# A change to a kernel

A Trainium2 kernel in raw Bass. Each change is traced through the code before it is run; then its result is given, and at the end why.

## The inputs

From the reference program:

~~~python
kernel_name = 'mk_adaln_d1_jaxref_r4_b88a9c'
~~~

The reference program's inputs, by name, type and shape:

~~~text
L0_attn_x: float32 [8, 512, 256]
L0_attn_in_proj_w: float32 [1024, 256]
L0_attn_conv_w: float32 [512, 4]
L0_attn_conv_b: float32 [512]
L0_attn_x_proj_w: float32 [48, 512]
L0_attn_dt_proj_w: float32 [512, 16]
L0_attn_dt_proj_b: float32 [512]
L0_attn_A_log: float32 [512, 16]
L0_attn_D: float32 [512]
L0_attn_out_proj_w: float32 [256, 512]
L0_attn_ln1_w: float32 [256]
L0_attn_ln1_b: float32 [256]
L0_attn_ffn_w1: float32 [512, 256]
L0_attn_ffn_b1: float32 [512]
L0_attn_ffn_w2: float32 [256, 512]
L0_attn_ffn_b2: float32 [256]
L0_attn_ln2_w: float32 [256]
L0_attn_ln2_b: float32 [256]
L0_ffn_gate_w: float32 [256, 8]
L0_ffn_gate_b: float32 [8]
L0_ffn_w1: float32 [8, 256, 1024]
L0_ffn_b1: float32 [8, 1024]
L0_ffn_w2: float32 [8, 1024, 256]
L0_ffn_b2: float32 [8, 256]
L0_c: float32 [8, 256]
L0_wmod: float32 [256, 1536]
~~~

## The kernel

This version passes the check below. Parts that the changes do not touch are left out, as marked.

~~~python
import concourse.bass as bass
from concourse import mybir
from contextlib import ExitStack
B, L, DM = 8, 512, 256
DI, DS, DC, DTR = 512, 16, 4, 16
NE, FF = 8, 1024
P = 128
TT = L // P
FT = DM // P
JT = DI // P
UNITS = JT * DS
SLOT = 2
NSLOT = UNITS // SLOT
PAIRS = UNITS // 2
NBX = 3
NHC = 4
# ... lines 17 to 26 stand in the diff
U32 = mybir.dt.uint32
I32 = mybir.dt.int32
ALU = mybir.AluOpType
ACT = mybir.ActivationFunctionType
AX = mybir.AxisListType
def wait(engine, sem, value):
    if isinstance(value, int) and value <= 0:
        return
    engine.wait_ge(sem, value)
def wait_apart(engine, sem, value, long_done):
    if not isinstance(value, int):
        value = engine.to_reg(value)
    engine.wait_ge(long_done, 1)
    wait(engine, sem, value)
class Ordered:
    def __init__(self, engine, sem, n):
        self.engine, self.sem, self.n, self.at = engine, sem, n, 0
# ... lines 44 to 46 left out
    def settle(self, seq):
        wait(self.engine, self.sem, seq * self.n + self.at)
    def settle_apart(self, seq, long_done):
        wait_apart(self.engine, self.sem, seq * self.n + self.at, long_done)
# ... lines 51 to 58 stand in the diff
            return ctx.enter_context(nc.sbuf_tensor(name, shape, dt))
        def sem(name):
            return ctx.enter_context(nc.semaphore(name))
        w_in = sb("w_in", [P, FT, 2 * DI])
# ... lines 63 to 72 left out
        f1_b = sb("f1_b", [P, JT])
        ln1_w = sb("ln1_w", [P, FT])
        ln1_b = sb("ln1_b", [P, FT])
        a_neg = sb("a_neg", [P, JT, DS])
# ... lines 77 to 84 stand in the diff
        h_t = sb("h_t", [P, FT, L])
        h_res = sb("h_res", [P, FT, L])
        xs = sb("xs", [P, 2, JT, L])
        zs = sb("zs", [P, JT, L])
        x_dbl = sb("x_dbl", [DTR + 2 * DS, L])
        soft = sb("soft", [P, L])
# ... lines 91 to 102 left out
        x1 = sb("x1", [P, TT, DM])
        h3 = sb("h3", [P, TT, RW])
# ... lines 105 to 127 left out
        cond_t = flat_b[:, 3072:3072 + FT * B].rearrange("p (k b) -> p k b", k=FT)
        mod8 = flat_b[0:B, 3328:3328 + 6 * DM].rearrange("p (k n) -> p k n", k=6)
        row8 = flat_b[0:B, 4864:4864 + 5 * DM].rearrange("p (k n) -> p k n", k=5)
        ln2w8 = flat_b[0:B, 6144:6144 + DM]
        ln2b8 = flat_b[0:B, 6400:6400 + DM]
        mag8 = flat_b[0:B, 6656:6656 + 2 * DM].rearrange("p (k n) -> p k n", k=2)
# ... lines 134 to 141 stand in the diff
        bp = [ctx.enter_context(nc.psum_tensor(f"bp{i}", [P, L], F32)) for i in range(2)]
        loaded = sem("loaded")
        rows_stored = sem("rows_stored")
        inits_stored = sem("inits_stored")
        x_loaded = sem("x_loaded")
        res_loaded = sem("res_loaded")
        bc_stored = sem("bc_stored")
        bc_loaded = [sem(f"bc_loaded{g}") for g in range(4)]
        x1_stored = sem("x1_stored")
# ... lines 151 to 205 left out
        slots_ready = sem("slots_ready")
# ... lines 207 to 211 left out
        pp_own = sem("pp_own")
# ... lines 213 to 215 left out
        def program(engine, prelude, front, gates, back, scan, last_front=None):
# ... lines 217 to 233 left out
        def _(sp):
            def prelude():
                for dst, src in (
# ... lines 237 to 254 left out
                    (gate_b[:, :], t["gate_b"]),
                    (ln2w8, t["ln2_w"].to_broadcast([B, DM])),
                    (ln2b8, t["ln2_b"].to_broadcast([B, DM])),
                    (ident[:, :], t["ident"]),
# ... lines 259 to 277 stand in the diff
            def store_bc(s):
                sp.wait_ge(xdbl_ready, s + 1)
                sp.dma_start(d["bc"], x_dbl[DTR:DTR + 2 * DS, :]).then_inc(bc_stored, 16)
                sp.wait_ge(bc_stored, 16 * (s + 1))
            def load_bc(g):
                def step(s):
                    wait(sp, hc_ready, s * UNITS - (UNITS - (JT - 1) * DS - 4 * (g + 1)))
                    n = slice(4 * g, 4 * g + 4)
                    for dst, at in ((b_bc, 0), (c_bc, DS)):
                        src = d["bc"][at + 4 * g:at + 4 * g + 4, :].unsqueeze(0).to_broadcast([P, 4, L])
                        sp.dma_start(dst[:, n, :], src).then_inc(bc_loaded[g], 16)
                return step
            def load_res(s):
                wait(sp, x1_stored, 16 * s)
                wait(sp, n3_ready, s)
# ... lines 293 to 302 stand in the diff
                    gates={}, back={2: [load_res], 20: [store_x1]}, scan=lambda s, n: None)
            sp.wait_ge(x1_stored, 16 * B)
        @block.gpsimd
        def _(pool):
            own = Ordered(pool, p_own, 3)
# ... lines 308 to 314 stand in the diff
                last.then_inc(pool_set, 1)
            def softplus(j):
                def step(s):
                    par = s % 2
                    pool.wait_ge(log_ready, s * JT + j + 1)
                    pool.wait_ge(relu_ready, s * JT + j + 1)
                    wait(pool, exp_done, (s - 1) * UNITS + (j + 1) * DS)
                    nc.gpsimd.tensor_tensor(dt[:, j, :], relu_dt[:, :], soft[:, :], ALU.add).then_inc(dt_ready, 1)
                    pool.wait_ge(dt_ready, s * JT + j + 1)
                    nc.gpsimd.tensor_tensor(u[:, j, :], dt[:, j, :], xs[:, par, j, :], ALU.mult).then_inc(u_ready, 1)
                return step
            def copy_res(s):
                wait(pool, out_full, s)
                wait_apart(pool, h_ready, FT * (s + 1), pool_set)
                nc.gpsimd.tensor_copy(h_res[:, :, :], h_t[:, :, :]).then_inc(res_copied, 1)
            def gate_y(j):
                def step(s):
                    pool.wait_ge(y_read, JT * s + j + 1)
                    pool.wait_ge(z_ready, s + 1)
                    nc.gpsimd.tensor_tensor(yg[:, j, :], yg[:, j, :], zs[:, j, :], ALU.mult).then_inc(y_gated, 1)
                return step
            def row(k):
                return mod_row[:, k, :].unsqueeze(1).to_broadcast([P, TT, DM])
            def residual(s):
                pool.wait_ge(n2_ready, s + 1)
                pool.wait_ge(res_loaded, 32 * (s + 1))
# ... lines 341 to 344 left out
                nc.gpsimd.tensor_tensor(x1[:, :, :], norm[:, :, :], x1[:, :, :], ALU.add).then_inc(x1_ready, 1)
            def modulate(s):
# ... lines 347 to 349 left out
                wait(pool, scattered, 16 * 2 * TT * s)
                nc.gpsimd.tensor_tensor(h3[:, :, 0:DM], norm[:, :, :], row(3), ALU.add).then_inc(h3_ready, 1)
                own.finish()
            def scatter(s):
                wait_apart(pool, slots_ready, s + 1, pool_set)
# ... lines 355 to 359 left out
            def products(s, n):
# ... lines 361 to 366 left out
                wait(pool, scan_done, UNITS * s + back_to)
                nc.gpsimd.tensor_tensor(bx[:, q % NBX, :, :], u[:, j, :].unsqueeze(1).to_broadcast([P, 2, L]),
                                        b_bc[:, st:st + 2, :], ALU.mult).then_inc(bx_ready, 1)
            program(pool, prelude,
                    front={26: [softplus(0)]},
                    gates={2: [softplus(1)], 4: [softplus(2)], 6: [softplus(3)], 8: [copy_res],
# ... lines 373 to 375 left out
            pool.wait_ge(scattered, 16 * 2 * TT * B)
        @block.scalar
        def _(act):
            def prelude():
# ... lines 380 to 385 left out
                nc.scalar.activation(a_neg[:, :, :], a_neg[:, :, :], ACT.Identity, scale=-1.0,
                                     bias=zero_bias[:, 0:1]).then_inc(a_ready, 1)
                act.wait_ge(a_ready, 2)
            def guess(sem_in, n_in, k_in, sem_out, lnv_, rstd_):
                def step(s):
                    act.wait_ge(sem_in, n_in * s + k_in)
                    nc.scalar.activation(rstd_, lnv_, ACT.Ln, bias=zero_bias[:, 0:1]).then_inc(sem_out, 1)
                    act.wait_ge(sem_out, 2 * (n_in * s + k_in) - 1)
                    nc.scalar.activation(rstd_, rstd_, ACT.Exp, scale=-0.5, bias=zero_bias[:, 0:1]).then_inc(sem_out, 1)
                return step
            def hidden(s):
# ... lines 397 to 400 left out
                for f in range(FT):
                    nc.scalar.activation(h_t[:, f, :], fp[f][:, :], ACT.Identity, scale=mod_now[:, 2 + f:3 + f],
                                         bias=mod_now[:, f:f + 1]).then_inc(h_ready, 1)
            def tap(j):
                def step(s):
                    if j == 0:
                        wait(act, u_ready, JT * (s - 1))
                        wait(act, y_read, JT * (s - 1))
                    wait_apart(act, xin_full, JT * s + j + 1, consts_set)
                    nc.scalar.activation(xs[:, s % 2, j, :], fp[j % 2][:, :], ACT.Identity,
                                         scale=conv_w[:, j, DC - 1:DC], bias=conv_b[:, j:j + 1]).then_inc(tap_last, 1)
# ... lines 412 to 421 left out
            def copy_z(j):
                def step(s):
                    act.wait_ge(zin_full, JT * s + j + 1)
                    if j == 0:
                        wait(act, y_gated, JT * s)
                    nc.scalar.activation(zs[:, j, :], fp[(1, 1, 1, 0)[j]][:, :], ACT.Identity,
                                         bias=zero_bias[:, 0:1]).then_inc(z_copied, 1)
                return step
            def copy_xdbl(s):
# ... lines 431 to 433 left out
                nc.scalar.activation(x_dbl[:, :], fp[0][0:DTR + 2 * DS, :], ACT.Identity,
                                     bias=zero_bias[0:DTR + 2 * DS, 0:1]).then_inc(xdbl_ready, 1)
            def softlog(j):
                def step(s):
                    act.wait_ge(dt_full, JT * s + j + 1)
                    wait(act, dt_ready, JT * s + j)
                    nc.scalar.activation(soft[:, :], fp[(1, 0, 0, 0)[j]][:, :], ACT.Abs,
                                         bias=dt_b[:, j:j + 1]).then_inc(abs_taken, 1)
                    act.wait_ge(abs_taken, JT * s + j + 1)
                    nc.scalar.activation(soft[:, :], soft[:, :], ACT.Exp, scale=-1.0,
                                         bias=zero_bias[:, 0:1]).then_inc(a_own, 1)
                    act.wait_ge(a_own, JT * s + j + 1)
                    nc.scalar.activation(soft[:, :], soft[:, :], ACT.Ln, bias=ones[:, 0:1]).then_inc(log_ready, 1)
                return step
            def hidden2(s):
                act.wait_ge(n1t_full, s + 1)
                wait(act, logits_full, s)
                for f in range(FT):
                    nc.scalar.activation(h2_t[:, f, :], bp[f][:, :], ACT.Identity, scale=ln1_w[:, f:f + 1],
                                         bias=ln1_b[:, f:f + 1]).then_inc(h2_ready, 1)
            def copy_f1(j):
                def step(s):
                    act.wait_ge(f1_full, JT * s + j + 1)
                    if j == 0:
                        wait(act, f2_full, s)
                    nc.scalar.activation(f1[:, j, :], bp[j % 2][:, :], ACT.Identity,
                                         bias=f1_b[:, j:j + 1]).then_inc(f1_copied, 1)
                return step
            def copy_h3(s):
                act.wait_ge(h3t_full, s + 1)
                for f in range(FT):
                    nc.scalar.activation(h2_t[:, f, :], bp[f][:, :], ACT.Identity,
                                         bias=zero_bias[:, 0:1]).then_inc(h3t_ready, 1)
# ... lines 467 to 475 left out
            program(act, prelude,
# ... lines 477 to 479 left out
                    gates={1: [softlog(1)], 2: [copy_z(0)], 3: [softlog(2)], 4: [copy_z(1)],
# ... lines 481 to 487 left out
        def _(pe):
# ... lines 489 to 517 left out
            def x_in(j):
                def step(s):
                    pe.wait_ge(h_ready, FT * (s + 1))
                    if j >= 2:
                        pe.wait_ge(conv_done, JT * s + j - 1)
                    in_proj(fp[j % 2][:, :], j * P).then_inc(xin_full, 1)
                return step
            def z_in(j):
                def step(s):
                    if j == 0:
                        pe.wait_ge(relu_ready, JT * s + 1)
                    elif j == 3:
                        pe.wait_ge(relu_ready, JT * s + JT)
                    else:
                        pe.wait_ge(z_copied, JT * s + j)
                    in_proj(fp[(1, 1, 1, 0)[j]][:, :], DI + j * P).then_inc(zin_full, 1)
# ... lines 534 to 540 left out
            def dt_proj(j):
                def step(s):
                    pe.wait_ge(xdbl_ready, s + 1)
                    if j >= 2:
                        pe.wait_ge(relu_ready, JT * s + j)
                    nc.tensor.matmul(fp[(1, 0, 0, 0)[j]][:, :], w_dt[:, j * P:(j + 1) * P], x_dbl[0:DTR, :],
                                     start=True, stop=True).then_inc(dt_full, 1)
# ... lines 548 to 563 left out
            def ffn1(j):
                def step(s):
                    pe.wait_ge(h2_ready, FT * (s + 1))
                    if j >= 2:
                        pe.wait_ge(f1_copied, JT * s + j - 1)
                    for f in range(FT):
                        last = nc.tensor.matmul(bp[j % 2][:, :], w_f1[:, f, j * P:(j + 1) * P], h2_t[:, f, :],
                                                start=(f == 0), stop=(f == FT - 1))
                    last.then_inc(f1_full, 1)
# ... lines 573 to 584 left out
            def turn_h3(s):
                pe.wait_ge(h3_ready, s + 1)
                transposes(h3, bp).then_inc(h3t_full, 1)
            def gate(s):
                pe.wait_ge(h3t_ready, FT * (s + 1))
# ... lines 590 to 596 left out
            def rank(s):
# ... lines 598 to 600 left out
                nc.tensor.matmul(bp[1][:, TT * NE:2 * TT * NE], ones[:, :], m, start=True, stop=True).then_inc(rank_full, 1)
            def state_sum(s, n):
                for k in range(n * SLOT, (n + 1) * SLOT):
                    j, st = divmod(k, DS)
                    if st == 0:
                        wait(pe, y_read, JT * s + j)
# ... lines 607 to 612 left out
            program(pe, prelude_all,
                    front={11: [turn_x], 13: [x_in(0)], 14: [x_in(1)], 16: [x_in(2)], 17: [x_in(3)],
                           22: [x_proj], 24: [dt_proj(0)]},
                    gates={0: [dt_proj(1)], 1: [z_in(0)], 2: [dt_proj(2)], 3: [z_in(1)], 4: [dt_proj(3)],
# ... lines 617 to 621 left out
        def _(dve):
# ... lines 623 to 626 left out
            def link(ins):
                pre[0] += 1
                ins.then_inc(v0_own, 1)
                dve.wait_ge(v0_own, pre[0])
# ... lines 631 to 636 stand in the diff
                for k in range(3):
                    link(nc.vector.tensor_copy(mod8[:, 2 * k:2 * k + 2, :].rearrange("p k n -> p (k n)"), ss[k][0:B, :]))
                nc.vector.tensor_copy(mod_col[:, 0:2, :].rearrange("p k b -> p (k b)"),
                                      ysum[:, 0:2 * B]).then_inc(mod_copied, 1)
                nc.vector.tensor_scalar(mod_col[:, 2:4, :].rearrange("p k b -> p (k b)"), ysum[:, 2 * B:4 * B],
                                        1.0, None, ALU.add).then_inc(mod_copied, 1)
# ... lines 643 to 654 left out
                nc.vector.tensor_copy(row8[:, 4, :], mag8[:, 1, :]).then_inc(rows_ready, 1)
            def row_stats(s, o, src, eps, var_sem, bufs):
# ... lines 657 to 665 left out
                nc.vector.tensor_scalar(lnv_[:, :], mv_[:, :, 1], eps, None, ALU.add).then_inc(var_sem, 1)
            def row_norm(s, o, src, dst, log_sem, log_at, ready, bufs):
# ... lines 668 to 686 left out
            def norm_x(s):
                row_norm(s, own_front, lambda q: xrow[:, q, :], lambda q: xrow[:, q, :],
                         ln0_log, 2 * (s + 1), x_normed, front_bufs)
                wait(dve, h_ready, FT * s)
                nc.vector.tensor_copy(mod_now[:, :], mod_col[:, :, s]).then_inc(mod_copied, 1)
                own_front.finish()
            def conv(j):
                def step(s):
                    dve.wait_ge(tap_last, JT * s + j + 1)
                    for k in range(1, DC):
                        dst = xs[:, s % 2, j, k:L]
                        ins = nc.vector.scalar_tensor_tensor(dst, fp[j % 2][:, 0:L - k], conv_w[:, j, DC - 1 - k:DC - k],
                                                             dst, ALU.mult, ALU.add)
                        if k < DC - 1:
                            ins.then_inc(tap_own, 1)
                            dve.wait_ge(tap_own, (JT * s + j) * (DC - 2) + k)
                        else:
                            ins.then_inc(conv_done, 1)
                return step
            def relu(j):
                def step(s):
                    dve.wait_ge(abs_taken, JT * s + j + 1)
                    wait(dve, dt_ready, JT * s + j)
                    nc.vector.tensor_scalar(relu_dt[:, :], fp[(1, 0, 0, 0)[j]][:, :], dt_b[:, j:j + 1], 0.0,
                                            ALU.add, ALU.max).then_inc(relu_ready, 1)
                return step
            def read_y(j):
                def step(s):
                    dve.wait_ge(y_summed, UNITS * s + (j + 1) * DS)
                    if j == 0:
                        wait(dve, out_full, s)
                    nc.vector.scalar_tensor_tensor(yg[:, j, :], xs[:, s % 2, j, :], d_skip[:, j:j + 1], ysum[:, :],
                                                   ALU.mult, ALU.add).then_inc(y_read, 1)
# ... lines 720 to 725 left out
            def norm1(s):
                wait(dve, h3_ready, s)
                row_norm(s, own, half, lambda q: norm[:, q, :], ln_log, 6 * s + 2, n1_ready, back_bufs)
            def leaky(s):
                dve.wait_ge(f1_copied, JT * (s + 1))
                nc.vector.scalar_tensor_tensor(f1[:, :, :], f1[:, :, :], SLOPE, f1[:, :, :],
                                               ALU.mult, ALU.max).then_inc(f1_ready, 1)
# ... lines 733 to 743 left out
            def top2(s):
# ... lines 745 to 761 left out
                nc.vector.tensor_tensor(picks[:, :, :], pick1[:, :, :], pick2[:, :, :], ALU.add).then_inc(picks_ready, 1)
            def slots(s):
                dve.wait_ge(rank_full, s + 1)
                wait(dve, scattered, 16 * 2 * TT * s)
# ... lines 766 to 770 left out
                for q in range(TT):
                    nc.vector.tensor_tensor(slot_f[:, q, :], slot_f[:, q, :], count[:, :], ALU.add)
                    own.done(nc.vector.tensor_tensor(count[:, :], count[:, :], of_tile[:, q, :], ALU.add))
                    own.settle(s)
                for k, pick in enumerate((pick1, pick2)):
                    own.done(nc.vector.tensor_tensor(prod[:, :, :], slot_f[:, :, :], pick[:, :, :], ALU.mult))
# ... lines 777 to 786 stand in the diff
                if k % 2 == 0:
                    dve.wait_ge(bx_ready, PAIRS * s + k // 2 + 1)
                bank = ss[k % NSS][:, :]
                nc.vector.tensor_tensor_scan(bank, bank, bx[:, (k // 2) % NBX, k % 2, :], 0.0,
                                             ALU.mult, ALU.add).then_inc(scan_done, 1)
            def times_c(k, s):
# ... lines 793 to 795 left out
                wait(dve, y_summed, UNITS * s + k + 1 - NHC)
                nc.vector.tensor_tensor(hc[:, k % NHC, :], ss[k % NSS][:, :], c_bc[:, k % DS, :],
                                        ALU.mult).then_inc(hc_ready, 1)
# ... lines 799 to 805 left out
            program(dve, prelude,
                    front={6: [stats_x], 9: [norm_x], 15: [conv(0)], 16: [conv(1)], 18: [conv(2)], 19: [conv(3)], 25: [relu(0)]},
                    gates={1: [relu(1)], 3: [relu(2)], 5: [relu(3)], 8: [read_y(0)], 16: [read_y(1)], 24: [read_y(2)]},
                    back={0: [read_y(3)], 4: [stats1], 7: [norm1], 14: [leaky], 16: [stats2], 18: [norm2],
# ... lines 810 to 816 stand in the diff
    ctx = ExitStack()
    with ctx:
        def sb(name, shape, dt=F32):
            return ctx.enter_context(nc.sbuf_tensor(name, shape, dt))
        def ps(name):
            return ctx.enter_context(nc.psum_tensor(name, [P, 512], F32))
        def sem(name):
            return ctx.enter_context(nc.semaphore(name))
# ... lines 825 to 831 left out
        origin = sb("origin", [1, NE])
        owned = sb("owned", [1, NTILE, NE])
        under = sb("under", [1, NTILE, NE])
# ... lines 835 to 852 stand in the diff
        consts_in = sem("consts_in")
# ... lines 854 to 943 stand in the diff
                    for m in (2 * c, 2 * c + 1):
# ... lines 945 to 955 stand in the diff
                pe.wait_ge(rows_in[par], 16 * (i + 1))
                wait(pe, rows_t_ready, j - 1)
                for f in range(FT):
                    for k in range(RB):
                        last = nc.tensor.transpose(turn[par][:, f * ROWS + k * P:f * ROWS + (k + 1) * P],
                                                   rows[par][:, k, f * P:(f + 1) * P], ident[:, :])
# ... lines 962 to 968 stand in the diff
                        for f in range(FT):
                            last = nc.tensor.matmul(up[c][:, (m % 2) * ROWS:(m % 2 + 1) * ROWS],
                                                    w1[par][:, f, m * P:(m + 1) * P], rows_t[par][:, f, :],
# ... lines 972 to 978 stand in the diff
                    for m in range(MT):
# ... lines 980 to 998 stand in the diff
            def link(ins):
                n[0] += 1
                ins.then_inc(tab_own, 1)
                dve.wait_ge(tab_own, n[0])
            dve.wait_ge(consts_in, 48)
# ... lines 1004 to 1020 left out
            link(nc.vector.tensor_tensor(under[:, :, :], owned[:, :, :], per_tile(e_iota8[0:1, :]), ALU.mult))
            link(nc.vector.tensor_reduce(tab_f[:, NTILE:2 * NTILE], under[:, :, :], AX.X, ALU.add))
            link(nc.vector.tensor_scalar(row_f[:, 2, :], tile_no[:, :], float(ROWS), -float(IDLE_ROW),
                                         ALU.mult, ALU.add))
            link(nc.vector.tensor_tensor(row_f[:, 2, :], row_f[:, 2, :], row_f[:, 0, :], ALU.mult))
            link(nc.vector.scalar_tensor_tensor(tab_f[:, 0:NTILE], row_f[:, 2, :], float(IDLE_ROW), row_f[:, 1, :],
# ... lines 1027 to 1077 stand in the diff
    import concourse.bacc as bacc
    from concourse.bass_utils import run_bass_kernel_spmd
    a = {k: np.asarray(v) for k, v in inputs.items()}
    m = {k[len("L0_attn_"):]: v for k, v in a.items() if k.startswith("L0_attn_")}
# ... lines 1082 to 1108 left out
~~~

## The check

Each version is built for the chip and then run in the instruction-level simulator with its race detector on. The run must end, and the outputs must be finite and agree with the reference within bounds. A version can fail by a data race, a semaphore race, a deadlock, NaN or inf, wrong values, a read of memory that it has not written, or a refusal by the build. The simulator fills memory that was never written with NaN and refuses most reads of bytes that still belong to an earlier tile.

## Change 1, to the kernel above

~~~diff
--- before.py
+++ after.py
@@ -17,10 +17,9 @@
 NSS = 3
 ROWS = 256
 CAP = B * L + ROWS
-NTILE = 2 * B * L // ROWS + NE
+NTILE = (2 * B * L + NE * (ROWS - 1)) // ROWS
 IDLE_ROW = NE * CAP
-DUMP = B * L
-RW = DM + 1
+RW = DM + 2
 LN_EPS_OUT, LN_EPS_IN = 1e-5, 1e-12
 SLOPE = 0.01
 F32 = mybir.dt.float32
@@ -51,8 +50,9 @@
     def finish(self):
         assert self.at == self.n, (self.at, self.n)
         self.at = 0
-def scan_program(nc, t, d, keep):
-    ident, ones, e_iota8, e_base, count = (keep[k] for k in ("ident", "ones", "e_iota8", "e_base", "count"))
+def scan_program(nc, t, d, out, keep):
+    ident, ones, zero_bias, e_iota8, e_base, count = (
+        keep[k] for k in ("ident", "ones", "zero_bias", "e_iota8", "e_base", "count"))
     ctx = ExitStack()
     with ctx:
         def sb(name, shape, dt=F32):
@@ -77,8 +77,7 @@
         f2_b = sb("f2_b", [1, DM])
         gate_b = sb("gate_b", [1, NE])
         before = sb("before", [P, P])
-        zero_bias = sb("zero_bias", [P, 1])
-        token_no = sb("token_no", [P, TT])
+        token_no = sb("token_no", [P, 2, TT])
         mod_col = sb("mod_col", [P, 4, B])
         mod_now = sb("mod_now", [P, 4])
         xrow = sb("xrow", [P, TT, DM])
@@ -134,8 +133,7 @@
         sgn8 = flat_b[0:B, 7168:7168 + 2 * DM].rearrange("p (k n) -> p k n", k=2)
         flat_c = c_bc[:, :, :].rearrange("p n l -> p (n l)")
         pad_rows = flat_c[:, 0:2 * RW].rearrange("p (k n) -> p k n", k=2)
-        pad_no = flat_c[:, 1024:1025]
-        zeros = flat_c[:, 2048:2048 + DM]
+        pad_no = flat_c[:, 1024:1026]
         ss = [ctx.enter_context(nc.psum_tensor(f"ss{i}", [P, L], F32)) for i in range(NSS)]
         ysum = ctx.enter_context(nc.psum_tensor("ysum", [P, L], F32))
         fp = [ctx.enter_context(nc.psum_tensor(f"fp{i}", [P, L], F32)) for i in range(2)]
@@ -259,19 +257,19 @@
                     (before[:, :], t["before"]),
                     (e_base[:, :], t["e_base"].to_broadcast([P, NE])),
                     (e_iota8[:, :], t["e_iota"].to_broadcast([P, NE])),
-                    (token_no[:, :], t["token_no"]),
+                    (token_no[:, 0, :], t["token_no"]),
                 ):
                     sp.dma_start(dst, src).then_inc(loaded, 16)
                 sp.wait_ge(rows_ready, 1)
-                sp.dma_start(d["mod_rows"], row8).then_inc(rows_stored, 16)
-                sp.wait_ge(rows_stored, 16)
+                sp.dma_start(d["mod_rows"], row8[:, 0:4, :]).then_inc(rows_stored, 16)
+                sp.dma_start(d["gate_rows"][0:B, :], row8[:, 4, :]).then_inc(rows_stored, 16)
                 sp.wait_ge(pool_set, 1)
-                zsrc = zeros.unsqueeze(1).to_broadcast([P, (DUMP + P) // P, DM])
-                sp.dma_start(d["acc"].rearrange("(k p) n -> p k n", p=P), zsrc).then_inc(inits_stored, 16)
+                sp.dma_start(d["gate_rows"][B:B + 1, :], pad_rows[0:1, 0, 0:DM]).then_inc(rows_stored, 16)
+                sp.wait_ge(rows_stored, 48)
                 sp.dma_start(d["region"][IDLE_ROW:IDLE_ROW + ROWS, :].rearrange("(k p) n -> p k n", p=P),
                              pad_rows).then_inc(inits_stored, 16)
                 sp.dma_start(d["pads"], pad_rows).then_inc(inits_stored, 16)
-                sp.wait_ge(inits_stored, 48)
+                sp.wait_ge(inits_stored, 32)
             def load_x(s):
                 wait(sp, x_normed, s)
                 sp.dma_start(xrow[:, :, :], t["x"][s, :, :].rearrange("(k p) n -> p k n", p=P)).then_inc(x_loaded, 16)
@@ -293,10 +291,10 @@
                 wait(sp, h3_ready, s)
                 sp.dma_start(x1[:, :, :], t["x"][s, :, :].rearrange("(k p) n -> p k n", p=P)).then_inc(res_loaded, 16)
                 sp.dma_start(mod_row[:, :, :],
-                             d["mod_rows"][bass.ds(s, 1), 0:4, :].to_broadcast([P, 4, DM])).then_inc(res_loaded, 16)
+                             d["mod_rows"][bass.ds(s, 1), :, :].to_broadcast([P, 4, DM])).then_inc(res_loaded, 16)
             def store_x1(s):
                 sp.wait_ge(x1_ready, s + 1)
-                sp.dma_start(d["x1"][s, :, :].rearrange("(k p) n -> p k n", p=P), x1[:, :, :]).then_inc(x1_stored, 16)
+                sp.dma_start(out[s, :, :].rearrange("(k p) n -> p k n", p=P), x1[:, :, :]).then_inc(x1_stored, 16)
             program(sp, prelude,
                     front={0: [load_x], 24: [store_bc], 26: [load_bc(0)], 27: [load_bc(1)],
                            29: [load_bc(2)], 31: [load_bc(3)]},
@@ -308,7 +306,8 @@
             def prelude():
                 nc.gpsimd.memset(flat_c[:, 0:4096], 0.0).then_inc(pp_own, 1)
                 pool.wait_ge(pp_own, 1)
-                nc.gpsimd.iota(pad_no.bitcast(U32), [[0, 1]], base=DUMP, channel_multiplier=1).then_inc(pp_own, 1)
+                nc.gpsimd.iota(pad_no[:, 0:1].bitcast(U32), [[0, 1]], base=0, channel_multiplier=1)
+                nc.gpsimd.iota(pad_no[:, 1:2].bitcast(U32), [[0, 1]], base=B, channel_multiplier=0).then_inc(pp_own, 1)
                 pool.wait_ge(pp_own, 2)
                 for k in range(2):
                     last = nc.gpsimd.tensor_copy(pad_rows[:, k, DM:RW].bitcast(U32), pad_no.bitcast(U32))
@@ -631,6 +630,7 @@
             def prelude():
                 nc.vector.memset(ones[:, :], 1.0)
                 nc.vector.memset(zero_bias[:, :], 0.0)
+                nc.vector.memset(token_no[:, 1, :], 0.0)
                 nc.vector.memset(count[:, :], 0.0).then_inc(consts_set, 1)
                 dve.wait_ge(loaded, 16 * NW)
                 dve.wait_ge(mod_full, 2)
@@ -777,10 +777,12 @@
                     own.settle(s)
                     own.done(nc.vector.tensor_reduce(slot_s[:, k, :], prod[:, :, :], AX.X, ALU.add))
                     own.settle(s)
-                nc.vector.tensor_copy(h3[:, :, DM].bitcast(U32), token_no[:, :])
+                for k in range(2):
+                    nc.vector.tensor_copy(h3[:, :, DM + k].bitcast(U32), token_no[:, k, :])
                 own.done(nc.vector.tensor_copy(slot_i[:, :, :], slot_s[:, :, :]))
                 own.settle(s)
-                nc.vector.tensor_scalar(token_no[:, :], token_no[:, :], float(L), None, ALU.add).then_inc(slots_ready, 1)
+                nc.vector.tensor_scalar(token_no[:, 0, :], token_no[:, 0, :], float(L), None, ALU.add)
+                nc.vector.tensor_scalar(token_no[:, 1, :], token_no[:, 1, :], 1.0, None, ALU.add).then_inc(slots_ready, 1)
                 own.finish()
             def recur(k, s):
                 dve.wait_ge(exp_done, UNITS * s + k + 1)
@@ -810,7 +812,7 @@
                           21: [stats3], 23: [norm3], 28: [top2], 30: [slots]},
                     scan=scans)
 def expert_program(nc, t, d, out, keep):
-    ident, e_iota8, e_base, count = (keep[k] for k in ("ident", "e_iota8", "e_base", "count"))
+    ident, zero_bias, e_iota8, e_base, count = (keep[k] for k in ("ident", "zero_bias", "e_iota8", "e_base", "count"))
     RB = ROWS // P
     MT = FF // P
     STEPS = B * L // ROWS
@@ -835,18 +837,20 @@
         row_f = sb("row_f", [1, 3, NTILE])
         tab_f = sb("tab_f", [1, 2 * NTILE + NE])
         tab = sb("tab", [1, 2 * NTILE + NE], I32)
-        pads = sb("pads", [P, RB, RW])
+        w1_all = sb("w1_all", [P, NE, FT * FF])
+        w2_all = sb("w2_all", [P, NE, MT * DM])
+        b1_all = sb("b1_all", [P, NE, MT])
+        b2_all = sb("b2_all", [P, NE, DM])
         rows = [sb(f"rows{i}", [P, RB, RW]) for i in range(2)]
         w1 = [sb(f"w1_{i}", [P, FT, FF]) for i in range(2)]
         w2 = [sb(f"w2_{i}", [P, MT, DM]) for i in range(2)]
         b1 = [sb(f"b1_{i}", [P, MT]) for i in range(2)]
-        b2 = [sb(f"b2_{i}", [P, DM]) for i in range(2)]
         rows_t = [sb(f"rows_t{i}", [P, FT, ROWS]) for i in range(2)]
+        tokens = [sb(f"tokens{i}", [P, RB, 2], U32) for i in range(2)]
+        gates = [sb(f"gates{i}", [P, RB, DM]) for i in range(2)]
         hidden = [sb(f"hidden{i}", [P, MT, ROWS]) for i in range(2)]
+        pads = hidden[0][:, :, :].rearrange("p m n -> p (m n)")[:, 0:RB * RW].rearrange("p (k n) -> p k n", k=RB)
         result = [sb(f"result{i}", [P, RB, DM]) for i in range(2)]
-        acc = [sb(f"acc{i}", [P, TT, DM]) for i in range(2)]
-        x1 = [sb(f"x1_{i}", [P, TT, DM]) for i in range(2)]
-        gb = [sb(f"gb{i}", [P, DM]) for i in range(2)]
         up = [ps(f"up{i}") for i in range(4)]
         turn = [ps(f"turn{i}") for i in range(2)]
         down = [ps(f"down{i}") for i in range(2)]
@@ -854,90 +858,98 @@
         tab_own = sem("tab_own")
         tab_ready = sem("tab_ready")
         padded = sem("padded")
+        experts_in = sem("experts_in")
         rows_in = [sem(f"rows_in{i}") for i in range(2)]
-        w1_in = [sem(f"w1_in{i}") for i in range(2)]
-        w2_in = [sem(f"w2_in{i}") for i in range(2)]
+        w1_ready = sem("w1_ready")
+        w2_ready = sem("w2_ready")
         turned = sem("turned")
         rows_t_ready = sem("rows_t_ready")
+        gates_in = [sem(f"gates_in{i}") for i in range(2)]
         up_full = sem("up_full")
         hidden_ready = sem("hidden_ready")
         down_full = sem("down_full")
+        biased = sem("biased")
         result_ready = sem("result_ready")
         added = sem("added")
-        final_in = [sem(f"final_in{i}") for i in range(2)]
-        scaled = sem("scaled")
-        final_ready = sem("final_ready")
-        out_stored = [sem(f"out_stored{i}") for i in range(2)]
         block = ctx.enter_context(nc.Block())
+        PAIRS_OF_TILES = NTILE // 2
+        assert NTILE % 2 == 1
+        def tile_loop(engine, step):
+            step(0, 0, 0)
+            step(1, 1, 0)
+            with engine.Fori(0, PAIRS_OF_TILES - 1) as i:
+                step(2 * i + 2, 0, i + 1)
+                step(2 * i + 3, 1, i + 1)
+            step(NTILE - 1, 0, PAIRS_OF_TILES)
+        def expert_of(engine, j):
+            return engine.value_load(tab[0:1, bass.ds(j + NTILE, 1)], min_val=0, max_val=NE - 1)
         @block.sync
         def _(sp):
             sp.dma_start(steps[:, :], t["steps"]).then_inc(consts_in, 16)
             sp.dma_start(tile_no[:, :], t["tile_no"]).then_inc(consts_in, 16)
-            sp.dma_start(pads[:, :, :], d["pads"]).then_inc(consts_in, 16)
+            sp.dma_start(pads, d["pads"]).then_inc(consts_in, 16)
             sp.wait_ge(consts_in, 48)
             sp.wait_ge(tab_ready, 1)
             for e in range(NE):
                 end = sp.value_load(tab[0:1, 2 * NTILE + e:2 * NTILE + e + 1], min_val=0, max_val=NE * CAP - ROWS)
                 sp.dma_start(d["region"][bass.ds(end, ROWS), :].rearrange("(k p) n -> p k n", p=P),
-                             pads[:, :, :]).then_inc(padded, 16)
+                             pads).then_inc(padded, 16)
             sp.wait_ge(padded, 16 * NE)
-            def load_tile(j, par, i):
+            def load_rows(j, par, i):
                 row = sp.value_load(tab[0:1, bass.ds(j, 1)], min_val=0, max_val=IDLE_ROW)
-                e = sp.value_load(tab[0:1, bass.ds(j + NTILE, 1)], min_val=0, max_val=NE - 1)
-                wait(sp, added, 32 * (j - 1))
+                wait(sp, rows_t_ready, j - 1)
                 sp.dma_start(rows[par][:, :, :],
                              d["region"][bass.ds(row, ROWS), :].rearrange("(k p) n -> p k n", p=P)).then_inc(rows_in[par], 16)
-                sp.dma_start(w1[par][:, :, :],
-                             t["w1"][e, :, :].rearrange("(k p) n -> p k n", p=P)).then_inc(w1_in[par], 16)
-                sp.dma_start(b1[par][:, :], t["b1"][e, :, :]).then_inc(w1_in[par], 16)
-                sp.dma_start(w2[par][:, :, :],
-                             t["w2"][e, :, :].rearrange("(k p) n -> p k n", p=P)).then_inc(w2_in[par], 16)
-                sp.dma_start(b2[par][:, :], t["b2"][bass.ds(e, 1), :].to_broadcast([P, DM])).then_inc(w2_in[par], 16)
-            load_tile(0, 0, 0)
-            load_tile(1, 1, 0)
-            with sp.Fori(0, NTILE // 2 - 1) as i:
-                load_tile(2 * i + 2, 0, i + 1)
-                load_tile(2 * i + 3, 1, i + 1)
-            sp.wait_ge(added, 32 * NTILE)
-            def load_final(s, par):
-                wait(sp, out_stored[par], 16 * (s // 2))
-                sp.dma_start(acc[par][:, :, :],
-                             d["acc3"][s, :, :].rearrange("(k p) n -> p k n", p=P)).then_inc(final_in[par], 16)
-                sp.dma_start(x1[par][:, :, :],
-                             d["x1"][s, :, :].rearrange("(k p) n -> p k n", p=P)).then_inc(final_in[par], 16)
-                sp.dma_start(gb[par][:, :],
-                             d["mod_rows"][s, 4:5, :].to_broadcast([P, DM])).then_inc(final_in[par], 16)
-            for s in range(B):
-                load_final(s, s % 2)
-                if s:
-                    sp.wait_ge(final_ready, s)
-                    sp.dma_start(out[s - 1, :, :].rearrange("(k p) n -> p k n", p=P),
-                                 acc[(s - 1) % 2][:, :, :]).then_inc(out_stored[(s - 1) % 2], 16)
-            sp.wait_ge(final_ready, B)
-            sp.dma_start(out[B - 1, :, :].rearrange("(k p) n -> p k n", p=P),
-                         acc[(B - 1) % 2][:, :, :]).then_inc(out_stored[(B - 1) % 2], 16)
-            for par in range(2):
-                sp.wait_ge(out_stored[par], 16 * (B // 2))
+            tile_loop(sp, load_rows)
         @block.gpsimd
         def _(pool):
+            def load_gates(j, par):
+                wait(pool, result_ready, j - 1)
+                for k in range(RB):
+                    wait_apart(pool, rows_t_ready, j + 1, tab_ready)
+                    nc.gpsimd.indirect_dma_start(
+                        gates[par][:, k, :], None, d["gate_rows"],
+                        bass.IndirectOffsetOnAxis(tokens[par][:, k, 1:2], 0)).then_inc(gates_in[par], 16)
             def add_rows(j, par):
                 pool.wait_ge(result_ready, j + 1)
                 for k in range(RB):
                     wait_apart(pool, added, RB * 16 * j + 16 * k, tab_ready)
                     nc.gpsimd.indirect_dma_start(
-                        d["acc"], bass.IndirectOffsetOnAxis(rows[par][:, k, DM:RW].bitcast(U32), 0),
+                        d["out_rows"], bass.IndirectOffsetOnAxis(tokens[par][:, k, 0:1], 0),
                         result[par][:, k, :], None, compute_op=ALU.add).then_inc(added, 16)
+            load_gates(0, 0)
+            load_gates(1, 1)
             add_rows(0, 0)
-            add_rows(1, 1)
-            with pool.Fori(0, NTILE // 2 - 1) as i:
+            with pool.Fori(0, PAIRS_OF_TILES - 1) as i:
+                load_gates(2 * i + 2, 0)
+                add_rows(2 * i + 1, 1)
+                load_gates(2 * i + 3, 1)
                 add_rows(2 * i + 2, 0)
-                add_rows(2 * i + 3, 1)
-            pool.wait_ge(added, 32 * NTILE)
+            load_gates(NTILE - 1, 0)
+            add_rows(NTILE - 2, 1)
+            add_rows(NTILE - 1, 0)
+            pool.wait_ge(added, RB * 16 * NTILE)
         @block.scalar
         def _(act):
+            for e in range(NE):
+                for dst, src in (
+                    (w1_all[:, e, :].rearrange("p (k n) -> p k n", k=FT), t["w1"][e, :, :].rearrange("(k p) n -> p k n", p=P)),
+                    (b1_all[:, e, :], t["b1"][e, :, :]),
+                    (w2_all[:, e, :].rearrange("p (k n) -> p k n", k=MT), t["w2"][e, :, :].rearrange("(k p) n -> p k n", p=P)),
+                    (b2_all[:, e, :], t["b2"][e:e + 1, :].to_broadcast([P, DM])),
+                ):
+                    act.dma_start(dst, src).then_inc(experts_in, 16)
+            act.wait_ge(tab_ready, 1)
+            def copy_w2(j, par, i):
+                e = expert_of(act, j)
+                act.wait_ge(experts_in, 64 * (e + 1))
+                wait_apart(act, down_full, j - 1, tab_ready)
+                nc.scalar.activation(w2[par][:, :, :].rearrange("p m n -> p (m n)"),
+                                     w2_all[:, bass.ds(e, 1), :].rearrange("p o n -> p (o n)"), ACT.Identity,
+                                     bias=zero_bias[:, 0:1]).then_inc(w2_ready, 1)
             def relu(j, par, i):
-                act.wait_ge(w1_in[par], 32 * (i + 1))
-                if not isinstance(j, int):
+                act.wait_ge(w1_ready, j + 1)
+                if not isinstance(j, int) or j > 1:
                     act.wait_ge(down_full, j - 1)
                 for c in range(4):
                     act.wait_ge(up_full, 4 * j + c + 1)
@@ -945,11 +957,10 @@
                         last = nc.scalar.activation(hidden[par][:, m, :], up[c][:, (m % 2) * ROWS:(m % 2 + 1) * ROWS],
                                                     ACT.Relu, bias=b1[par][:, m:m + 1])
                     last.then_inc(hidden_ready, 1)
-            relu(0, 0, 0)
-            relu(1, 1, 0)
-            with act.Fori(0, NTILE // 2 - 1) as i:
-                relu(2 * i + 2, 0, i + 1)
-                relu(2 * i + 3, 1, i + 1)
+            def tile(j, par, i):
+                copy_w2(j, par, i)
+                relu(j, par, i)
+            tile_loop(act, tile)
         @block.tensor
         def _(pe):
             def turn_rows(j, par, i):
@@ -962,7 +973,7 @@
                 last.then_inc(turned, 1)
             def up_product(j, par, i):
                 pe.wait_ge(rows_t_ready, j + 1)
-                pe.wait_ge(w1_in[par], 32 * (i + 1))
+                pe.wait_ge(w1_ready, j + 1)
                 for c in range(4):
                     wait(pe, hidden_ready, 4 * j - 4 + c + 1)
                     for m in (2 * c, 2 * c + 1):
@@ -972,7 +983,7 @@
                                                     start=(f == 0), stop=(f == FT - 1))
                     last.then_inc(up_full, 1)
             def down_product(j, par, i):
-                pe.wait_ge(w2_in[par], 32 * (i + 1))
+                pe.wait_ge(w2_ready, j + 1)
                 pe.wait_ge(hidden_ready, 4 * (j + 1))
                 wait(pe, result_ready, j - 1)
                 for k in range(RB):
@@ -980,19 +991,19 @@
                         last = nc.tensor.matmul(down[par][:, k * DM:(k + 1) * DM], hidden[par][:, m, k * P:(k + 1) * P],
                                                 w2[par][:, m, :], start=(m == 0), stop=(m == MT - 1))
                 last.then_inc(down_full, 1)
-            def pair(i, more_tiles):
+            def pair(i, following=True):
                 up_product(2 * i, 0, i)
                 turn_rows(2 * i + 1, 1, i)
                 down_product(2 * i, 0, i)
                 up_product(2 * i + 1, 1, i)
-                if more_tiles:
-                    turn_rows(2 * i + 2, 0, i + 1)
+                turn_rows(2 * i + 2, 0, i + 1)
                 down_product(2 * i + 1, 1, i)
             turn_rows(0, 0, 0)
-            pair(0, True)
-            with pe.Fori(0, NTILE // 2 - 2) as i:
-                pair(i + 1, True)
-            pair(NTILE // 2 - 1, False)
+            pair(0)
+            with pe.Fori(0, PAIRS_OF_TILES - 1) as i:
+                pair(i + 1)
+            up_product(NTILE - 1, 0, PAIRS_OF_TILES)
+            down_product(NTILE - 1, 0, PAIRS_OF_TILES)
         @block.vector
         def _(dve):
             n = [0]
@@ -1027,51 +1038,56 @@
                                                 ALU.add, ALU.add))
             link(nc.vector.tensor_tensor(tab_f[:, 2 * NTILE:], e_base[0:1, :], count[0:1, :], ALU.add))
             nc.vector.tensor_copy(tab[:, :], tab_f[:, :]).then_inc(tab_ready, 1)
-            def copy_rows(j, par):
+            dve.wait_ge(tab_ready, 1)
+            def copy_rows(j, par, i):
                 dve.wait_ge(turned, j + 1)
                 wait(dve, up_full, 4 * (j - 1))
-                nc.vector.tensor_copy(rows_t[par][:, :, :].rearrange("p f n -> p (f n)"),
-                                      turn[par][:, :]).then_inc(rows_t_ready, 1)
-            def bias_rows(j, par, i):
-                dve.wait_ge(w2_in[par], 32 * (i + 1))
+                nc.vector.tensor_copy(rows_t[par][:, :, :].rearrange("p f n -> p (f n)"), turn[par][:, :])
+                wait(dve, added, RB * 16 * (j - 1))
+                nc.vector.tensor_copy(tokens[par][:, :, :], rows[par][:, :, DM:RW].bitcast(U32)).then_inc(rows_t_ready, 1)
+            def copy_w1(j, par, i):
+                e = expert_of(dve, j)
+                dve.wait_ge(experts_in, 64 * (e + 1))
+                wait_apart(dve, hidden_ready, 4 * (j - 1), tab_ready)
+                nc.vector.tensor_copy(b1[par][:, :], b1_all[:, bass.ds(e, 1), :].rearrange("p o n -> p (o n)"))
+                nc.vector.tensor_copy(w1[par][:, :, :].rearrange("p m n -> p (m n)"),
+                                      w1_all[:, bass.ds(e, 1), :].rearrange("p o n -> p (o n)")).then_inc(w1_ready, 1)
+            def finish_rows(j, par, i):
+                e = expert_of(dve, j)
                 dve.wait_ge(down_full, j + 1)
-                wait(dve, added, 32 * (j - 1))
+                wait(dve, added, RB * 16 * (j - 1))
                 nc.vector.tensor_tensor(result[par][:, :, :], down[par][:, :].rearrange("p (k n) -> p k n", k=RB),
-                                        b2[par][:, :].unsqueeze(1).to_broadcast([P, RB, DM]),
-                                        ALU.add).then_inc(result_ready, 1)
-            def pair(i, more_tiles):
-                copy_rows(2 * i + 1, 1)
-                bias_rows(2 * i, 0, i)
-                if more_tiles:
-                    copy_rows(2 * i + 2, 0)
-                bias_rows(2 * i + 1, 1, i)
-            copy_rows(0, 0)
-            pair(0, True)
-            with dve.Fori(0, NTILE // 2 - 2) as i:
-                pair(i + 1, True)
-            pair(NTILE // 2 - 1, False)
-            for s in range(B):
-                par = s % 2
-                dve.wait_ge(final_in[par], 48 * (s // 2 + 1))
-                nc.vector.tensor_tensor(acc[par][:, :, :], acc[par][:, :, :],
-                                        gb[par][:, :].unsqueeze(1).to_broadcast([P, TT, DM]), ALU.mult).then_inc(scaled, 1)
-                dve.wait_ge(scaled, s + 1)
-                nc.vector.tensor_tensor(acc[par][:, :, :], acc[par][:, :, :], x1[par][:, :, :],
-                                        ALU.add).then_inc(final_ready, 1)
+                                        b2_all[:, bass.ds(e, 1), :].to_broadcast([P, RB, DM]), ALU.add).then_inc(biased, 1)
+                dve.wait_ge(gates_in[par], 16 * RB * (i + 1))
+                dve.wait_ge(biased, j + 1)
+                nc.vector.tensor_tensor(result[par][:, :, :], result[par][:, :, :], gates[par][:, :, :],
+                                        ALU.mult).then_inc(result_ready, 1)
+            def prepare(j, par, i):
+                copy_rows(j, par, i)
+                copy_w1(j, par, i)
+            def pair(i):
+                prepare(2 * i + 1, 1, i)
+                finish_rows(2 * i, 0, i)
+                prepare(2 * i + 2, 0, i + 1)
+                finish_rows(2 * i + 1, 1, i)
+            prepare(0, 0, 0)
+            pair(0)
+            with dve.Fori(0, PAIRS_OF_TILES - 1) as i:
+                pair(i + 1)
+            finish_rows(NTILE - 1, 0, PAIRS_OF_TILES)
 def build(nc, t, out):
     d = {
-        "mod_rows": nc.dram_tensor("mod_rows", (B, 5, DM), F32).ap(),
+        "mod_rows": nc.dram_tensor("mod_rows", (B, 4, DM), F32).ap(),
+        "gate_rows": nc.dram_tensor("gate_rows", (B + 1, DM), F32).ap(),
         "bc": nc.dram_tensor("bc", (2 * DS, L), F32).ap(),
-        "x1": nc.dram_tensor("x1_rows", (B, L, DM), F32).ap(),
         "region": nc.dram_tensor("region", (IDLE_ROW + ROWS, RW), F32).ap(),
         "pads": nc.dram_tensor("pad_tile", (P, 2, RW), F32).ap(),
-        "acc": nc.dram_tensor("expert_sum", (DUMP + P, DM), F32).ap(),
+        "out_rows": out.rearrange("s l n -> (s l) n"),
     }
-    d["acc3"] = d["acc"][0:B * L, :].rearrange("(s l) n -> s l n", s=B)
     with ExitStack() as ctx:
         keep = {name: ctx.enter_context(nc.sbuf_tensor(name, [P, n], F32)) for name, n in
-                (("ident", P), ("ones", P), ("e_iota8", NE), ("e_base", NE), ("count", NE))}
-        scan_program(nc, t, d, keep)
+                (("ident", P), ("ones", P), ("zero_bias", 1), ("e_iota8", NE), ("e_base", NE), ("count", NE))}
+        scan_program(nc, t, d, out, keep)
         expert_program(nc, t, d, out, keep)
 def kernel(**inputs):
     import numpy as np
~~~

### Trace

1. Hunks in order.
   - Constants: NTILE, DUMP removed, RW 257 to 258.
   - `scan_program` signature; `zero_bias` moves into `keep`; `token_no` becomes [P,2,TT].
   - `pad_no` has two columns; `zeros` is gone.
   - Sync prelude: `mod_rows`, `gate_rows`, `rows_stored` 48, `inits_stored` 32.
   - `store_x1` writes `out`; pool makes two iotas; DVE memsets `token_no[:,1]`; `slots` writes two token columns.
   - Expert program: resident `w1_all`, `w2_all`, `b1_all`, `b2_all`; `tokens`, `gates`; `pads` aliases `hidden[0]`; new semaphores `experts_in`, `w1_ready`, `w2_ready`, `gates_in`, `biased`. The final pass is removed and every engine loop is rewritten.
   - `build`: DRAM tensors and `out_rows`.

2. NTILE. (8192 + 8·255)//256 = 10232//256 = 39. The sum of ceil(c/256) over 8 experts holding 8192 rows is at most 39, so no tile is missing. 39 is odd, so the assert holds and PAIRS_OF_TILES = 19. `tile_loop` runs 0, 1, then i = 0..17 giving 2..37, then 38.

3. Prelude. `gate_rows[0:B]` comes from `row8[:, 4, :]` after `rows_ready`. Row B comes from zeroed `pad_rows` after `pool_set`. Three DMAs give 48, and the wait is for all 48. Two DMAs on `inits_stored` give 32, all waited. `flat_b` and `flat_c` are reused only by later loads on sync. The first iota has no increment; the second finishes on each Q7 core after the first, and completion needs all eight, so `pp_own` 2 covers both.

4. Tokens. `token_no[:,1,:]` is set to zero before the `count` memset that carries `consts_set`, and the DMA fills only column 0. In `slots` both copies precede `own.settle(s)`, then column 0 grows by 512 and column 1 by 1. `slots_ready` sits on the last instruction. The number of `own.done` calls is unchanged. The scatter lines are left out.

5. Pads. They now name output rows 0..127 with gate row 8 (zeros), so they add 0. Within one 128-row DMA, consecutive pads have distinct numbers. Can a pad meet a real token of the same number? The Trainium skill's DMA page says duplicates in one accumulating scatter lose one addend. A last tile holds an expert's latest tokens, so this needs an expert with very few tokens; about 1024 each is the average, and the printed lines do not settle the routing. A possible fault that depends on data.

6. SBUF of the expert program, bytes per partition: 65536·2 + 256 + 8192 (resident) = 139520; rows 4128; w1 16384; w2 16384; b1 64; rows_t 4096; tokens 32; gates 4096; hidden 16384; result 4096: total 205184. `keep` adds 1124; origin, owned, under, row_f, tab_f, tab add 3684: 209992. The budget is about 208 KiB, leaving about 2,800 for lines 825 to 831, which hold small one-row tables as far as their use shows. No overflow can be shown.

7. `pads` over `hidden[0]`. Sync waits `padded` 128 before the first `load_rows`. The first write of `hidden[0]` needs `up_full`, which needs `rows_t_ready`, `turned`, `rows_in[0]`. That chain starts after the wait.

8. Loop progress. DVE: prepare 0, prepare 1, finish 0, prepare 2, finish 1. Prepare 2 waits `turned` 3, `up_full` 4, `added` 32, `hidden_ready` 4. PE runs up 0, turn 1, down 0, up 1, turn 2, down 1, so turn 2 does not need finish 1. Pool runs gates 0, gates 1, add 0, then gates 2 (`rows_t_ready` 3), add 1, gates 3 (`rows_t_ready` 4), add 2. Prepare 3 needs `added` 64, which is add 1, issued after gates 2. Middle trip i = 9: gates 20, add 19, gates 21, add 20, same shape. Tail: gates 38, add 37, add 38; DVE finishes 38. No cycle.

9. Buffer reuse. `tokens[par]` is rewritten after `added` 32(j-1), so scatter j-2 has landed, and gather j-2 was waited through `gates_in` in finish j-2. `rows[par]` is reloaded after `rows_t_ready` j-1. `w1`/`b1` wait `hidden_ready` 4(j-1); `w2` waits `down_full` j-1. `gates_in[par]` gets 32 per tile and the next pair needs `result_ready` j-1, so its increments do not mix between tiles. The accumulates wait for each other's full `added` count, and the plain `out` stores finish at `x1_stored` 16·B in the earlier block.

10. `experts_in`. Act issues, for e = 0..7, four DMAs, each `act.dma_start(dst, src).then_inc(experts_in, 16)`, with no wait between them: 32 DMAs, final value 512. The readers wait `act.wait_ge(experts_in, 64 * (e + 1))` and `dve.wait_ge(experts_in, 64 * (e + 1))`. With e = 0 at tile 0 (if expert 0 has any row) the wait is 64, while up to 32 DMAs may be in flight. Must these 64 come from expert 0's four DMAs? Each DMA raises the count in single steps from up to 16 engines, and the `b1`, `b2` and weight transfers differ greatly in size.

11. Does the queue order close it? The same DMA page says completion is not FIFO per issuing engine, and that two DMAs in flight sharing one semaphore let a later one's early increments fill an earlier one's count. So 64 can be reached by, say, increments of expert 1's transfers while a part of `w1_all[:, 0, :]` is missing. Only the wait for e = 7 (512) is a total. Does another wait order act or DVE after all 32? `tab_ready` comes from DVE and does not depend on these loads. `w1_ready` follows the same partial wait. Nothing closes it.

12. Contrast with the removed loads: `w1_in[par]` had two DMAs per tile and waited for both (32), split by parity, with reload held by `added`. The removed blocks took that separation away. The dependent copy is then an unordered read of `w1_all` too, but it springs from the ambiguous wait.

13. Weighing. Steps 2 to 9 show sound counts and no cycle; step 5 is data-dependent. Step 11 holds on every run in which a tile of an expert below 7 is processed, and is met at tile 0. The forecast is a semaphore race on `experts_in`; the remaining doubt is whether the checker treats DMAs of one issuing queue as completing in order.

Verdict before the run: it fails with a semaphore race (chance of passing: 27 in 100).

### Result

The version failed with a semaphore race.

~~~text
SemaphoreRace: Activation (I-6643) waits for semaphore $178 experts_in >= 64, which can be met by Activation (I-6596) (incremented it to 16), Activation (I-6597) (incremented it to 32), Activation (I-6598) (incremented it to 48), Activation (I-6599) (incremented it to 64) and also by Activation (I-6624) (incremented it to 464), Activation (I-6625) (incremented it to 480), Activation (I-6626) (incremented it to 496), Activation (I-6627) (incremented it to 512): on hardware the wait may pass after either.
~~~

## Trying a fix

Steps 10 and 11 found this: the ScalarE wait I-6643 for `experts_in >= 64` can be met by I-6596 to I-6599 or, among others, I-6624 to I-6627, counted up to 512. Both readers, ScalarE's and VectorE's, need the total of the 32 loads.

~~~diff
--- before.py
+++ after.py
@@ -943,5 +943,5 @@
             def copy_w2(j, par, i):
                 e = expert_of(act, j)
-                act.wait_ge(experts_in, 64 * (e + 1))
+                act.wait_ge(experts_in, 64 * NE)
                 wait_apart(act, down_full, j - 1, tab_ready)
                 nc.scalar.activation(w2[par][:, :, :].rearrange("p m n -> p (m n)"),
@@ -1048,5 +1048,5 @@
             def copy_w1(j, par, i):
                 e = expert_of(dve, j)
-                dve.wait_ge(experts_in, 64 * (e + 1))
+                dve.wait_ge(experts_in, 64 * NE)
                 wait_apart(dve, hidden_ready, 4 * (j - 1), tab_ready)
                 nc.vector.tensor_copy(b1[par][:, :], b1_all[:, bass.ds(e, 1), :].rearrange("p o n -> p (o n)"))
~~~

The wait value becomes 64 * 8 = 512, the sum of all 32 DMAs, so no increment stands outside the count and all resident tensors have landed before either engine copies. The loads wait for nothing, so no cycle arises, and no buffer or register is added. The remaining doubt is a second fault behind the first: a register-valued wait in the rewritten loops, or the pad rows that now name real output rows. Chance of passing: 76 in 100.

The patched version passed the check.

The pass bears out the cause: with `64 * NE` both readers wait for all 32 loads. This cures the race but orders more than needed. Every tile now also waits for the loads of experts that it does not use, so the overlap of later experts' loads with the first tiles is given up. One semaphore per expert would be a narrower cure, but `e` is a value loaded at run time and no printed line waits on a semaphore chosen that way. Neither hunk was run alone, and the patched version was not run on a chip.

## Why change 1 failed

The rule that decides the case, where several DMAs raise one semaphore: an increment that a wait did not count is harmless only if it is ordered after the wait, or after the increments that the wait counted. The later experts' loads here were ordered after neither. The Trainium skill's DMA page supports this: completion is not first in, first out per issuing engine.

Before the change, each wait on `w1_in[par]` or `w2_in[par]` took in both DMAs of its tile. The next loads on that semaphore were held back by `wait(sp, added, 32 * (j - 1))`.

On a chip the failing wait could pass with part of `w1_all` or `w2_all` not landed, so bytes that are not yet the weights could be copied; the DMA page reports such stale reads on trn2. This kernel on a chip: not run.

The trace in hindsight. Steps 10 and 11 decided it, and they hold. The result settles the doubt left in step 13: the checker does not take DMAs from one issuing queue as completing in order. Step 3's claim about later use of `flat_b` and `flat_c` rests partly on left-out lines, and so does step 6's space total, though both versions got through the build. Step 5's possible duplicate between a pad row and a real token stands in the patched version too, since those lines are unchanged there; a pass does not settle it for a chip or for other routing.

To carry over. When several DMAs raise one semaphore, look at the increments that each wait does not count: each must be ordered after the wait, or after the increments that the wait counts. Where neither holds, an intermediate count such as `64 * (e + 1)` does not identify the first loads, even when one engine issues them all.
